# A change to a kernel

A Trainium2 kernel in raw Bass. Each change is traced through the code before it is run; then its result is given, and at the end why.

## The inputs

From the reference program:

~~~python
kernel_name = 'mk_lm_tower_d1_tok_ids1024_r4_8da2a8'
~~~

The reference program's inputs, by name, type and shape:

~~~text
x: int32 [16, 256]
L0_tok_weight: float32 [50257, 256]
L0_tok_lora_A: float32 [50257, 8]
L0_tok_lora_B: float32 [8, 256]
L0_attn_Wattn: float32 [256, 768]
L0_attn_battn: float32 [768]
L0_attn_Wproj: float32 [256, 256]
L0_attn_bproj: float32 [256]
L0_attn_embk: float32 [256, 16]
L0_attn_embv: float32 [256, 16]
L0_ffn_W_in: float32 [2040, 256]
L0_ffn_b_in: float32 [2040]
L0_ffn_W_out: float32 [256, 2040]
~~~

## The kernel

This version passes the check below. Parts that the changes do not touch are left out, as marked.

~~~python
import math
import numpy as np
import concourse.bass as bass
from concourse import mybir
from contextlib import ExitStack
F32 = mybir.dt.float32
BF16 = mybir.dt.bfloat16
F32R = mybir.dt.float32r
U32 = mybir.dt.uint32
ALU = mybir.AluOpType
ACT = mybir.ActivationFunctionType
AX = mybir.AxisListType
P = 128
BATCH, T, C, H = 16, 256, 256, 16
HD = C // H
TOK = BATCH * T
G = 8
GT = TOK // G
TILES = GT // P
GB = GT // T
BH = GB * H
CM = C // P
# ... lines 23 to 26 left out
PAR, DEPTH = 8, 7
WT = 2 * PAR
Q_PARTS = (0, 0, 1, 1, 0, 2)
K_PARTS = (0, 1, 0, 1, 2, 0)
KS = len(Q_PARTS) * HD
MASK = -1e30
SPAN = T + P
BLOCK = 8
JC = 16
QT = T // 4
def need(eng, sem, count):
    if not (isinstance(count, int) and count <= 0):
        eng.wait_ge(sem, count)
def apart(eng, waits_done):
    eng.sem_inc(waits_done, 1)
# ... lines 42 to 50 left out
def beyond(g):
    return isinstance(g, int) and g >= G
def last(g):
    return isinstance(g, int) and g == G - 1
def first(g):
    return isinstance(g, int) and g == 0
# ... lines 57 to 63 left out
def tower_kernel(nc, idx, tok_w, lora_a, lora_b, wattn, battn, vbias, wproj, bproj, embk_rev, embv_pad,
                 w_in, b_in, w_out, ident_in, tree_in, thr_in, out):
    ctx = ExitStack()
    with ctx:
        def sb(name, shape, dt=F32):
            return ctx.enter_context(nc.sbuf_tensor(name, shape, dt))
        def sem(name):
            return ctx.enter_context(nc.semaphore(name))
        def two(name):
            return [sem(f"{name}{n}") for n in range(2)]
        h_d = nc.dram_tensor("h_d", (TOK, C), F32, kind="Internal").ap()
        h2_d = nc.dram_tensor("h2_d", (TOK, C), F32, kind="Internal").ap()
        v_d = nc.dram_tensor("v_d", (TOK, C), F32, kind="Internal").ap()
        qk_d = nc.dram_tensor("qk_d", (2, 3, C, TOK), BF16, kind="Internal").ap()
        y1_d = nc.dram_tensor("y1_d", (C, TOK), F32, kind="Internal").ap()
        y2_d = nc.dram_tensor("y2_d", (C, TOK), F32, kind="Internal").ap()
        ps = ctx.enter_context(nc.psum_tensor("ps", [P, 8, 512], F32))
        def rows(dram, g):
            return dram[bass.ds(g * GT, GT), :].rearrange("(i p) c -> p i c", p=P)
        ident = sb("ident", [P, P])
        small = sb("small", [P, 32])
        consts = sem("consts")
        kb_ready = sem("kb_ready")
        psum_clear = sem("psum_clear")
        CONSTS = 16 * 5
        sp_waited, pool_waited, dve_waited = sem("sp_waited"), sem("pool_waited"), sem("dve_waited")
        idx_sb = sb("idx_sb", [P, TOK // P], mybir.dt.int32)
        idx_g = [sb(f"idx_g{n}", [P, TILES], mybir.dt.int32) for n in range(2)]
        idx_loaded, idx_ready = sem("idx_loaded"), sem("idx_ready")
        stage1 = ExitStack()
        def sb1(name, shape, dt=F32):
            return stage1.enter_context(nc.sbuf_tensor(name, shape, dt))
        w_loaded = sem("w_loaded")
        gathered = two("gathered")
        a_transposed, at_copied, lora_ready, h_made = (sem(n) for n in ("a_transposed", "at_copied", "lora_ready", "h_made"))
# ... lines 99 to 105 stand in the diff
        lb = sb1("lb", [RANK, C])
        staged = [sb1(f"staged{n}", [P, TILES, C]) for n in range(2)]
        staged_a = [sb1(f"staged_a{n}", [P, TILES, RANK]) for n in range(2)]
        at = sb1("at", [RANK, GT])
        h_new = [sb1(f"h_new{n}", [P, TILES, C]) for n in range(2)]
        stats = sb1("stats", [P, TILES, 6])
        mv = sb1("mv", [P, TILES, 2])
        ln = sb1("ln", [P, 4, TILES])
        xn = sb1("xn", [P, TILES, C])
# ... lines 115 to 128 stand in the diff
                ins.then_inc(chain, 1)
                dve.wait_ge(chain, n[0])
            for i in range(TILES):
                ins = nc.vector.bn_stats(st[:, i, :], src[:, i, :])
            link(ins)
            apart(dve, dve_waited)
            for i in range(TILES):
# ... lines 136 to 141 stand in the diff
            link(nc.vector.tensor_tensor(lnt[:, 3, :], lnt[:, 3, :], lnt[:, 0, :], ALU.mult))
            link(nc.vector.tensor_scalar(lnt[:, 3, :], lnt[:, 3, :], -0.5, 1.5, ALU.mult, ALU.add))
            link(nc.vector.tensor_tensor(lnt[:, 2, :], lnt[:, 2, :], lnt[:, 3, :], ALU.mult))
            for i in range(TILES):
                ins = nc.vector.tensor_scalar(dst[:, i, :], src[:, i, :], mvt[:, i, 0:1], lnt[:, 2, i:i + 1],
                                              ALU.subtract, ALU.mult)
            link_last = ins
            link_last.then_inc(done, 1)
# ... lines 150 to 153 left out
        stage1_done = sem("stage1_done")
        att = [sb2(f"att{n}", [P, BH, SPAN]) for n in range(2)]
        q_stack = [sb2(f"q_stack{n}", [KS + 1, BH, T], BF16) for n in range(2)]
        k_stack = sb2("k_stack", [KS, BH, T], BF16)
        r_stack = sb2("r_stack", [KS + 1, SPAN], BF16)
        ekp = sb2("ekp", [HD, 3, T], BF16)
# ... lines 160 to 162 left out
        v_in = [sb2(f"v_in{n}", [P, TILES, C]) for n in range(2)]
# ... lines 164 to 174 left out
        w2_loaded, ek_loaded, ek_split, ek_stacked = sem("w2_loaded"), sem("ek_loaded"), sem("ek_split"), sem("ek_stacked")
        ones_ready = sem("ones_ready")
        q_loaded, v_loaded = two("q_loaded"), two("v_loaded")
        k_loaded, h_loaded = two("k_loaded"), sem("h_loaded")
        att2_full, att2_copied, att1_full, scores_ready = (sem(n) for n in ("att2_full", "att2_copied", "att1_full", "scores_ready"))
        st_full, maxes, max_ready, exp_done, pt_full = (sem(n) for n in ("st_full", "maxes", "max_ready", "exp_done", "pt_full"))
        pt_copied = two("pt_copied")
        y1_full, y1_copied, y1_stored, y2_full, y2_copied, y2_stored = (sem(n) for n in ("y1_full", "y1_copied", "y1_stored", "y2_full", "y2_copied", "y2_stored"))
        yc_loaded, y_summed, inv_ready = sem("yc_loaded"), sem("y_summed"), sem("inv_ready")
# ... lines 184 to 194 stand in the diff
            return stage3.enter_context(nc.sbuf_tensor(name, shape, dt))
        wi = sb3("wi", [P, CM, WT * P])
        wo = sb3("wo", [P, WT, C])
        wo_lo = sb3("wo_lo", [P, WT, C], F32R)
        h3 = [sb3(f"h3_{n}", [P, TILES, C]) for n in range(2)]
# ... lines 200 to 212 left out
        wi_hi = sb3("wi_hi", [P, CM, WT * P], F32R)
        wi_lo = sb3("wi_lo", [P, CM, WT * P], F32R)
        wo_hi = sb3("wo_hi", [P, WT, C], F32R)
# ... lines 216 to 219 left out
        w3_loaded, tree_loaded, tree_ready, w_hi, w_split = (sem(n) for n in ("w3_loaded", "tree_loaded", "tree_ready", "w_hi", "w_split"))
        x_rounded, hi_ready, lo_ready = (sem(n) for n in ("x_rounded", "hi_ready", "lo_ready"))
        h3_loaded, out_stored = two("h3_loaded"), two("out_stored")
        var3, std3, xn3_ready, x3_transposed, xt3_ready = (sem(n) for n in ("var3", "std3", "xn3_ready", "x3_transposed", "xt3_ready"))
        logit_full, dec_ready, acts_ready, reach_full, masked_ready, ffn_full, out_ready = (
# ... lines 225 to 230 stand in the diff
            sp.dma_start(ident[:], ident_in).then_inc(consts, 16)
            sp.dma_start(small[:, 0:6], battn).then_inc(consts, 16)
            sp.dma_start(small[:, 8:8 + WT], b_in).then_inc(consts, 16)
# ... lines 234 to 237 left out
            def store_h(g, half, par):
                sp.wait_ge(h_made, g + 1)
                apart(sp, sp_waited)
                sp.dma_start(rows(h_d, g), h_new[par][:]).then_inc(h_stored[par], 16)
            def store_qkv(g, half, par):
                for u in range(4):
# ... lines 244 to 284 stand in the diff
            sp.dma_start(ek[:, 0, :], embk_rev).then_inc(ek_loaded, 16)
            sp.dma_start(rv[:], bass.AP(embv_pad.tensor, 0, [[HD, P], [HD, T], [1, HD]])).then_inc(w2_loaded, 16)
            sp.dma_start(wp[:], wproj.rearrange("(m p) n -> p m n", p=P)).then_inc(w2_loaded, 16)
            sp.dma_start(bp[:], bproj.to_broadcast([P, C])).then_inc(w2_loaded, 16)
            deep_groups(sp, first1, body1)
            for pair, count in stage1_stored:
                for s in pair:
                    sp.wait_ge(s, count)
            sp.sem_inc(stage1_done, 1)
            def store_y(g):
                sp.wait_ge(y1_copied, 4 * (g + 1))
                apart(sp, sp_waited)
                for q in range(4):
                    dst = y1_d.rearrange("(a q d) t -> q d a t", q=4, d=HD)[q][:, :, bass.ds(g * GT, GT)]
                    sp.dma_start(dst, y1s[32 * q:32 * q + HD, :, :]).then_inc(y1_stored, 16)
                sp.wait_ge(y2_copied, 4 * (g + 1))
                apart(sp, sp_waited)
                for q in range(4):
                    for b in range(GB):
                        dst = y2_d.rearrange("(h d) t -> d h t", d=HD)[:, :, bass.ds(g * GT + b * T + q * QT, QT)]
                        src = y2s[32 * q:32 * q + HD, :, :].rearrange("p (h b) t -> p b h t", b=GB)[:, b]
                        sp.dma_start(dst, src).then_inc(y2_stored, 16)
                sp.wait_ge(y1_stored, 64 * (g + 1))
                apart(sp, sp_waited)
                need(sp, h2_stored, 16 * g)
                apart(sp, sp_waited)
                sp.dma_start(y1c[:], y1_d[:, bass.ds(g * GT, GT)].rearrange("(m p) t -> p m t", p=P)).then_inc(yc_loaded, 16)
                sp.wait_ge(y2_stored, 128 * (g + 1))
                apart(sp, sp_waited)
                sp.dma_start(y2c[:], y2_d[:, bass.ds(g * GT, GT)].rearrange("(m p) t -> p m t", p=P)).then_inc(yc_loaded, 16)
            def load_h1(g):
                sp.wait_ge(y_back, 2 * (g + 1))
                apart(sp, sp_waited)
                sp.dma_start(hin, rows(h_d, g)).then_inc(h_loaded, 16)
            def load_h(g, par):
                need(sp, out_ready, g - 1)
                apart(sp, sp_waited)
                sp.dma_start(h3[par][:], rows(h2_d, g)).then_inc(h3_loaded[par], 16)
            def store_h2(g):
                sp.wait_ge(h2_ready, g + 1)
# ... lines 325 to 331 stand in the diff
                if not first(g):
                    load_h1(g - 1)
                    store_h2(g - 1)
# ... lines 335 to 345 stand in the diff
                load_h(0, 0)
                store_h2(g)
            groups(sp, lambda: None, body2, last2)
            sp.wait_ge(h2_stored, 16 * G)
            def store(g, half, par):
                sp.wait_ge(out_ready, g + 1)
                apart(sp, sp_waited)
                sp.dma_start(rows(out, g), o3[par][:]).then_inc(out_stored[par], 16)
# ... lines 354 to 356 left out
            groups(sp, lambda: None, body3, store)
            for s in out_stored:
# ... lines 359 to 370 stand in the diff
                apart(pool, pool_waited)
                nc.gpsimd.tensor_copy(idx_g[par][:], idx_sb[:, bass.ds(g * TILES, TILES)]).then_inc(idx_ready, 1)
                pool.wait_ge(idx_ready, g + 1)
                apart(pool, pool_waited)
                for i in range(TILES):
                    off = bass.IndirectOffsetOnAxis(ap=idx_g[par][:, i:i + 1].bitcast(U32), axis=0)
                    pool.indirect_dma_start(staged[par][:, i, :], None, tok_w, off).then_inc(gathered[par], 16)
                    pool.indirect_dma_start(staged_a[par][:, i, :], None, lora_a, off).then_inc(gathered[par], 16)
            gather(0, 0, 0)
            gather(1, 0, 1)
# ... lines 381 to 386 stand in the diff
                pool.wait_ge(h_loaded, 16 * (g + 1))
                pool.wait_ge(proj_ready, 2 * (g + 1))
                nc.gpsimd.tensor_tensor(hin, hin, yn[:], ALU.add).then_inc(h2_ready, 1)
# ... lines 390 to 395 left out
        def _(act):
            def copy_at(g):
                act.wait_ge(a_transposed, g + 1)
                nc.scalar.activation(at[:], ps[0:RANK, 0, :], ACT.Copy).then_inc(at_copied, 1)
            def root1(g):
                act.wait_ge(var_ready, g + 1)
                nc.scalar.activation(ln[:, 1, :], ln[:, 0, :], ACT.Sqrt).then_inc(std_ready, 1)
            def round_xt(g, par):
                act.wait_ge(x_transposed, g + 1)
                nc.scalar.activation(xt_hi[par][:], ps[:, 3:5, :], ACT.Copy).then_inc(xt_rounded, 1)
# ... lines 406 to 415 stand in the diff
            def first1():
                copy_at(0)
# ... lines 418 to 421 left out
            def body1(g, half, par):
# ... lines 423 to 429 left out
                back1(g, 2, 4)
            act.wait_ge(consts, CONSTS)
            act.wait_ge(kb_ready, 1)
# ... lines 433 to 445 stand in the diff
                sc, pr = ps[:, 2 + x % 2, :], probs[x % 2]
                h, b = x // GB, x % GB
                nc.scalar.activation(pr[:, 0:P], sc[:, 0:P], ACT.Exp, bias=neg_max[:, x, 0:1],
                                     accum_out=sums[par][:, h, b, 0:1])
                nc.scalar.activation(pr[:, P:SPAN], sc[:, P:SPAN], ACT.Exp, bias=neg_max[:, x, 1:2],
                                     accum_out=sums[par][:, h, b, 1:2]).then_inc(exp_done, 1)
            def copy_pt(g, half, par, x):
                act.wait_ge(pt_full, BH * g + x + 1)
                nc.scalar.activation(att[par][:, x, :], ps[:, 4 + x % 2, 0:SPAN], ACT.Copy).then_inc(pt_copied[0], 1)
            def copy_y1(g, nb):
                act.wait_ge(y1_full, 4 * g + nb + 1)
                need(act, y1_stored, 64 * g)
                nc.scalar.activation(y1s[:, nb, :], ps[:, 6, :], ACT.Copy).then_inc(y1_copied, 1)
# ... lines 459 to 490 stand in the diff
                nc.scalar.activation(ln3[:, 1, :], ln3[:, 0, :], ACT.Sqrt).then_inc(std3, 1)
            def copy_x3(g, par):
                act.wait_ge(x3_transposed, g + 1)
                nc.scalar.activation(x_hi[par][:], ps[:, 0:2, :], ACT.Copy).then_inc(x_rounded, 1)
            def silus(g, p):
                for m in range(2):
                    if m == 0:
                        act.wait_ge(dec_ready, PAR * g + p + 1)
# ... lines 499 to 503 left out
            def high(g, p):
                for m in range(2):
                    act.wait_ge(masked_ready, WT * g + 2 * p + m + 1)
                    need(act, ffn_full, PAR * g + p - 1)
                    nc.scalar.activation(m_hi[p % 2][m][:], masked[p % 2][m][:], ACT.Copy).then_inc(hi_ready, 1)
# ... lines 509 to 524 left out
        def _(dve):
# ... lines 526 to 533 left out
                dve.wait_ge(ek_chain, links[0])
            link(nc.vector.tensor_copy(ekp[:, 0, :], ek[:, 0, :]))
# ... lines 536 to 542 stand in the diff
                for m in range(2):
                    ins = nc.vector.scalar_tensor_tensor(
                        h_new[par][:, 2 * m:2 * m + 2, :], ps[:, 1 + m, :].rearrange("p (i c) -> p i c", i=2), LORA_SCALE,
                        staged[par][:, 2 * m:2 * m + 2, :], ALU.mult, ALU.add)
# ... lines 547 to 561 stand in the diff
            def back1_v(g, half, par, m):
                dve.wait_ge(v_full, 2 * g + m + 1)
                nc.vector.tensor_tensor(v_out[par][:, 2 * m:2 * m + 2, :], ps[:, 7, :].rearrange("p (i c) -> p i c", i=2),
                                            vb[:, :].unsqueeze(1).to_broadcast([P, 2, C]), ALU.add).then_inc(v_copied, 1)
            def first1():
                front1(0, 0, 0)
                dve.wait_ge(wa_rounded, 1)
                nc.vector.tensor_tensor(wa_lo[:], wa[:], wa_hi[:].bitcast(F32), ALU.subtract).then_inc(wa_split, 1)
                low_xt(0, 0)
                front1(1, 0, 1)
            def body1(g, half, par):
                if not beyond(g + 1):
                    low_xt(g + 1, 1 - par)
# ... lines 575 to 582 stand in the diff
                    need(dve, v_stored[1 - par], 16 * (half + par))
            dve.wait_ge(w_loaded, 32)
            dve.wait_ge(psum_clear, 1)
            deep_groups(dve, first1, body1)
            def add(g, half, par, x):
                dve.wait_ge(att1_full, BH * g + x + 1)
                if x == 0:
                    dve.wait_ge(att2_copied, A_USES * (g + 1))
                row = att[par][:, x, :]
                nc.vector.tensor_tensor(row, ps[:, 0, 0:SPAN], row, ALU.add).then_inc(scores_ready, 1)
            def maxima(g, half, par, x):
                dve.wait_ge(st_full, BH * g + x + 1)
                nc.vector.tensor_reduce(neg_max[:, x, :], ps[:, 2 + x % 2, 0:SPAN].rearrange("p (n s) -> p n s", n=3),
                                        AX.X, ALU.max, negate=True).then_inc(maxes, 1)
                dve.wait_ge(maxes, BH * g + x + 1)
                nc.vector.tensor_tensor(neg_max[:, x, 1:2], neg_max[:, x, 1:2], neg_max[:, x, 2:3], ALU.min).then_inc(max_ready, 1)
            def copy_pt(g, half, par, x):
                dve.wait_ge(pt_full, BH * g + x + 1)
                nc.vector.tensor_copy(att[par][:, x, :], ps[:, 4 + x % 2, 0:SPAN]).then_inc(pt_copied[1], 1)
            def copy_y2(g, c):
                dve.wait_ge(y2_full, 4 * g + c + 1)
                need(dve, y2_stored, 128 * g)
                nc.vector.tensor_copy(y2s[:, :, c * JC:(c + 1) * JC],
                                      ps[:, 7 if c % 2 == 0 else 1, :].rearrange("p (j x) -> p x j", x=BH)).then_inc(y2_copied, 1)
            def tail_norm(g, par, a):
# ... lines 608 to 613 left out
                for j in range(2):
                    ins = nc.vector.tensor_tensor(
                        yn[:, 2 * a + j, :].rearrange("p (h d) -> p h d", h=H),
                        ps[:, 7, j * C:(j + 1) * C].rearrange("p (h d) -> p h d", h=H),
                        sums[par][:, :, a, j:j + 1].to_broadcast([P, H, HD]), ALU.mult)
                ins.then_inc(yn_ready, 1)
            def tail_proj(g, a):
# ... lines 621 to 643 stand in the diff
                    cols = slice(2 * P * p, 2 * P * (p + 1))
                    dve.wait_ge(w_hi, p + 1)
                    nc.vector.tensor_tensor(wi_lo[:, :, cols], wi[:, :, cols], wi_hi[:, :, cols].bitcast(F32), ALU.subtract)
                    nc.vector.tensor_tensor(wo_lo[:, 2 * p:2 * p + 2, :], wo[:, 2 * p:2 * p + 2, :],
                                            wo_hi[:, 2 * p:2 * p + 2, :].bitcast(F32), ALU.subtract).then_inc(w_split, 1)
# ... lines 649 to 708 left out
        def _(pe):
# ... lines 710 to 756 left out
            def body1(g, half, par):
# ... lines 758 to 761 left out
                pe.wait_ge(xt_ready, g + 1)
# ... lines 763 to 769 left out
            pe.wait_ge(psum_clear, 1)
            deep_groups(pe, first1, body1)
# ... lines 772 to 796 stand in the diff
                for n in range(3):
                    ins = nc.tensor.transpose(ps[:, 2 + x % 2, n * P:(n + 1) * P], att[par][:, x, n * P:(n + 1) * P], ident[:])
# ... lines 799 to 815 stand in the diff
                pe.wait_ge(*copied(g, x))
                vh = v_in[par]
                nc.tensor.matmul(ps[32 * q:32 * q + HD, 6, b * T:(b + 1) * T], vh[:, 2 * b, h * HD:(h + 1) * HD],
                                 att[par][:, x, 0:T], start=(b == 0), stop=False, skip_group_check=True)
                ins = nc.tensor.matmul(ps[32 * q:32 * q + HD, 6, b * T + P:(b + 1) * T], vh[:, 2 * b + 1, h * HD:(h + 1) * HD],
# ... lines 821 to 845 stand in the diff
                    pe.wait_ge(y2_copied, 4 * (g + 1))
                else:
# ... lines 848 to 861 left out
            def tail_proj(g, a):
                if a == 0:
                    pe.wait_ge(yt_copied, 2 * (g + 1))
                else:
                    pe.wait_ge(proj_ready, 2 * g + 1)
                for i in range(2):
                    for m in range(CM):
                        t = 2 * a + i
                        ins = nc.tensor.matmul(ps[:, 7, i * C:(i + 1) * C], yt[:, m, t * P:(t + 1) * P], wp[:, m, :],
# ... lines 871 to 890 stand in the diff
                        for step, at_steps in ((tail_back, BACK_AT), (tail_yt, YT_PE_AT), (tail_proj, PROJ_AT)):
                            if s in at_steps:
                                step(g - 1, at_steps.index(s))
            def first2():
                for n in range(A_USES):
# ... lines 896 to 903 stand in the diff
            pe.wait_ge(w2_loaded, 48)
            pe.wait_ge(ones_ready, 5)
            pe.wait_ge(ek_stacked, 16 * len(K_PARTS))
# ... lines 907 to 1006 left out
~~~

## The check

Each version is built for the chip and then run in the instruction-level simulator with its race detector on. The run must end, and the outputs must be finite and agree with the reference within bounds. A version can fail by a data race, a semaphore race, a deadlock, NaN or inf, wrong values, a read of memory that it has not written, or a refusal by the build. The simulator fills memory that was never written with NaN and refuses most reads of bytes that still belong to an earlier tile.

## Change 1, to the kernel above

~~~diff
--- before.py
+++ after.py
@@ -99,7 +99,7 @@
         var_ready, std_ready, xn_ready, x_transposed, xt_ready = (sem(n) for n in ("var_ready", "std_ready", "xn_ready", "x_transposed", "xt_ready"))
         qk_full, qk_copied, qk_rest, qk_part2, qk_part3 = (sem(n) for n in ("qk_full", "qk_copied", "qk_rest", "qk_part2", "qk_part3"))
         v_full, v_copied, wa_rounded, wa_split, xt_rounded = (sem(n) for n in ("v_full", "v_copied", "wa_rounded", "wa_split", "xt_rounded"))
-        h_stored, v_stored, parts_stored = two("h_stored"), two("v_stored"), two("parts_stored")
+        h_stored, v_stored, parts_stored = two("h_stored"), two("v_stored"), [sem(f"parts_stored{n}") for n in range(4)]
         dve_chain, ek_chain = sem("dve_chain"), sem("ek_chain")
         wa = sb1("wa", [P, CM, 3 * C])
         vb = sb1("vb", [P, C])
@@ -115,14 +115,13 @@
         wa_hi, wa_lo = sb1("wa_hi", [P, CM, 3 * C], F32R), sb1("wa_lo", [P, CM, 3 * C], F32R)
         xt_hi = [sb1(f"xt_hi{n}", [P, CM, GT], F32R) for n in range(2)]
         xt_lo = [sb1(f"xt_lo{n}", [P, CM, GT], F32R) for n in range(2)]
-        x32 = [sb1(f"x32_{n}", [P, GT]) for n in range(2)]
+        x32 = [sb1(f"x32_{n}", [P, GT]) for n in range(4)]
         rest = [sb1(f"rest{n}", [P, GT]) for n in range(2)]
-        parts = [sb1(f"parts{n}", [P, 3, GT], BF16) for n in range(2)]
+        parts = [sb1(f"parts{n}", [P, 3, GT], BF16) for n in range(4)]
         v_out = [sb1(f"v_out{n}", [P, TILES, C]) for n in range(2)]
-        STAGE1_STORES = None
-        stage1_stored = [(h_stored, 16 * G // 2), (v_stored, 16 * G // 2), (parts_stored, 16 * 2 * G)]
+        stage1_stored = [(h_stored, 16 * G // 2), (v_stored, 16 * G // 2), (parts_stored, 16 * G)]
         LN_LINKS = 7
-        def layer_norm(dve, call, src, st, mvt, lnt, dst, variance, std, done, chain):
+        def layer_norm(dve, call, src, st, mvt, lnt, dst, variance, std, done, chain, between=lambda: None):
             n = [call * LN_LINKS]
             def link(ins):
                 n[0] = n[0] + 1
@@ -136,6 +135,7 @@
                 ins = nc.vector.bn_aggr(mvt[:, i, :], st[:, i, :])
             link(ins)
             nc.vector.tensor_scalar(lnt[:, 0, :], mvt[:, :, 1], EPS, None, ALU.add).then_inc(variance, 1)
+            between()
             dve.wait_ge(std, call + 1)
             link(nc.vector.reciprocal(lnt[:, 2, :], lnt[:, 1, :]))
             link(nc.vector.tensor_tensor(lnt[:, 3, :], lnt[:, 2, :], lnt[:, 2, :], ALU.mult))
@@ -184,11 +184,24 @@
         y_back, yn_ready, yt_full, yt_copied, proj_full, proj_ready, h2_ready, h2_stored = (
             sem(n) for n in ("y_back", "yn_ready", "yt_full", "yt_copied", "proj_full", "proj_ready", "h2_ready", "h2_stored"))
         A_USES = SPAN // JC
-        STEPS = BH + 6
+        Y2_AT = {5 + k: (64 * k // 10, 64 * (k + 1) // 10) for k in range(10)}
+        Y2_COPY_AT = (8, 10, 13, 15)
         A_AT = {}
         for n in range(A_USES):
-            A_AT.setdefault(16 + n * (STEPS - 17) // A_USES, []).append(n)
-        BACK_AT, YT_PE_AT, YT_AT, PROJ_AT = (24, 26), (28, 30), (29, 31), (32, 34)
+            A_AT.setdefault(16 + n * 16 // A_USES, []).append(n)
+        BACK_AT, YT_PE_AT, YT_AT, PROJ_AT = (21, 23), (25, 27), (26, 28), (29, 31)
+        COPIES = [0 if x < BH // 2 else 1 for x in range(BH)]
+        def copied(g, x):
+            if x < 0:
+                return copied(g - 1, x + BH)
+            e = COPIES[x]
+            return pt_copied[e], COPIES.count(e) * g + COPIES[:x + 1].count(e)
+        def a_bank(g, n):
+            return n % 2 if first(g) else 1
+        def lagged(g, par, s, lag):
+            if s >= lag:
+                return [] if beyond(g) else [(g, par, s - lag)]
+            return [] if first(g) else [(g - 1, 1 - par, s - lag + BH)]
         stage2.close()
         stage3 = ExitStack()
         def sb3(name, shape, dt=F32):
@@ -225,6 +238,18 @@
             sem(n) for n in ("logit_full", "dec_ready", "acts_ready", "reach_full", "masked_ready", "ffn_full", "out_ready"))
         chain3 = sem("chain3")
         block = ctx.enter_context(nc.Block())
+        def start_q(eng, g, par):
+            for n, p in enumerate(Q_PARTS):
+                src = qk_d[0, p, :, bass.ds(g * GT, GT)].rearrange("(h d) t -> d h t", d=HD)
+                dst = q_stack[par][n * HD:(n + 1) * HD, :, :]
+                eng.dma_start(dst.rearrange("d (h b) t -> d h (b t)", h=H), src).then_inc(q_loaded[par], 16)
+        def start_v(eng, g, par):
+            eng.dma_start(v_in[par][:], rows(v_d, g)).then_inc(v_loaded[par], 16)
+        def start_k(eng, g, part):
+            for n, p in enumerate(K_PARTS):
+                src = qk_d[1, p, part * C // 2:(part + 1) * C // 2, bass.ds(g * GT, GT)].rearrange("(h d) t -> d h t", d=HD)
+                dst = k_stack[n * HD:(n + 1) * HD, part * BH // 2:(part + 1) * BH // 2, :]
+                eng.dma_start(dst.rearrange("d (h b) t -> d h (b t)", h=H // 2), src).then_inc(k_loaded[part], 16)
         @block.sync
         def _(sp):
             sp.dma_start(idx_sb[:], idx).then_inc(idx_loaded, 16)
@@ -244,41 +269,25 @@
                     sp.wait_ge(qk_part3, 4 * g + u + 1)
                     apart(sp, sp_waited)
                     dst = qk_d[u // 2, :, (u % 2) * P:(u % 2 + 1) * P, bass.ds(g * GT, GT)]
-                    sp.dma_start(dst.rearrange("n p t -> p n t"), parts[u % 2][:]).then_inc(parts_stored[u % 2], 16)
+                    sp.dma_start(dst.rearrange("n p t -> p n t"), parts[u][:]).then_inc(parts_stored[u], 16)
                 sp.wait_ge(v_copied, 2 * (g + 1))
                 apart(sp, sp_waited)
                 sp.dma_start(rows(v_d, g), v_out[par][:]).then_inc(v_stored[par], 16)
             def body1(g, half, par):
                 if not beyond(g + 2):
                     store_h(g + 2, half + 1, par)
-                if last(g):
-                    load_first()
                 store_qkv(g, half, par)
-            def load_q(g, par):
+            def load_q(g, par, half):
+                sp.wait_ge(att1_full, BH * (g - 1)) if not isinstance(g, int) else None
+                apart(sp, sp_waited)
+                start_q(sp, g, par)
                 need(sp, y1_full, 4 * (g - 1))
-                for n, p in enumerate(Q_PARTS):
-                    src = qk_d[0, p, :, bass.ds(g * GT, GT)].rearrange("(h d) t -> d h t", d=HD)
-                    dst = q_stack[par][n * HD:(n + 1) * HD, :, :]
-                    sp.dma_start(dst.rearrange("d (h b) t -> d h (b t)", h=H), src).then_inc(q_loaded[par], 16)
-                sp.dma_start(v_in[par][:], rows(v_d, g)).then_inc(v_loaded[par], 16)
+                apart(sp, sp_waited)
+                start_v(sp, g, par)
             def load_k(g, part):
-                if not first(g):
-                    sp.wait_ge(att1_full, BH * (g - 1) + BH // 2 * (part + 1))
-                    apart(sp, sp_waited)
-                for n, p in enumerate(K_PARTS):
-                    src = qk_d[1, p, part * C // 2:(part + 1) * C // 2, bass.ds(g * GT, GT)].rearrange("(h d) t -> d h t", d=HD)
-                    dst = k_stack[n * HD:(n + 1) * HD, part * BH // 2:(part + 1) * BH // 2, :]
-                    sp.dma_start(dst.rearrange("d (h b) t -> d h (b t)", h=H // 2), src).then_inc(k_loaded[part], 16)
-            def load_first():
-                sp.wait_ge(parts_stored[0], 32)
-                sp.wait_ge(parts_stored[1], 32)
-                sp.wait_ge(v_stored[0], 16)
-                load_q(0, 0)
-                load_k(0, 0)
-                load_k(0, 1)
-                sp.wait_ge(ek_split, 1)
-                for n, part in enumerate(K_PARTS):
-                    sp.dma_start(r_stack[n * HD:(n + 1) * HD, 0:T], ekp[:, part, :]).then_inc(ek_stacked, 16)
+                sp.wait_ge(att1_full, BH * (g - 1) + BH // 2 * (part + 1))
+                apart(sp, sp_waited)
+                start_k(sp, g, part)
             def first1():
                 store_h(0, 0, 0)
                 store_h(1, 0, 1)
@@ -325,7 +334,7 @@
                 apart(sp, sp_waited)
                 sp.dma_start(rows(h2_d, g), hin).then_inc(h2_stored, 16)
             def body2(g, half, par):
-                load_q(g + 1, 1 - par)
+                load_q(g + 1, 1 - par, half + par)
                 if not first(g):
                     store_y(g - 1)
                 load_k(g + 1, 0)
@@ -335,11 +344,11 @@
                 load_k(g + 1, 1)
             def last2(g, half, par):
                 store_y(g - 1)
-                load_h1(g - 1)
-                store_h2(g - 1)
                 sp.wait_ge(y2_full, 4 * (G - 1))
                 sp.dma_start(wi[:], w_in.rearrange("(m p) n -> p m n", p=P)).then_inc(w3_loaded, 16)
                 sp.dma_start(wo[:], w_out.rearrange("(m p) n -> p m n", p=P)).then_inc(w3_loaded, 16)
+                load_h1(g - 1)
+                store_h2(g - 1)
                 store_y(g)
                 load_h1(g)
                 sp.dma_start(treef[:], tree_in).then_inc(tree_loaded, 16)
@@ -359,12 +368,6 @@
                 sp.wait_ge(s, 16 * G // 2)
         @block.gpsimd
         def _(pool):
-            for n in range(2):
-                nc.gpsimd.memset(q_stack[n][KS:KS + 1, :, :], 1.0).then_inc(ones_ready, 1)
-            nc.gpsimd.memset(r_stack[0:KS, T:SPAN], 0.0).then_inc(ones_ready, 1)
-            nc.gpsimd.memset(r_stack[KS:KS + 1, 0:T], 0.0).then_inc(ones_ready, 1)
-            nc.gpsimd.memset(r_stack[KS:KS + 1, T:SPAN], MASK).then_inc(ones_ready, 1)
-            pool.wait_ge(ones_ready, 5)
             pool.wait_ge(idx_loaded, 16)
             def gather(g, half, par):
                 need(pool, h_made, g - 1)
@@ -381,6 +384,22 @@
             with pool.Fori(0, 3) as i:
                 gather(i * 2 + 2, i + 1, 0)
                 gather(i * 2 + 3, i + 1, 1)
+            pool.wait_ge(gathered[1], 32 * TILES * G // 2)
+            for n in range(2):
+                nc.gpsimd.memset(q_stack[n][KS:KS + 1, :, :], 1.0).then_inc(ones_ready, 1)
+            nc.gpsimd.memset(r_stack[0:KS, T:SPAN], 0.0).then_inc(ones_ready, 1)
+            nc.gpsimd.memset(r_stack[KS:KS + 1, 0:T], 0.0).then_inc(ones_ready, 1)
+            nc.gpsimd.memset(r_stack[KS:KS + 1, T:SPAN], MASK).then_inc(ones_ready, 1)
+            for s in parts_stored:
+                pool.wait_ge(s, 16)
+            pool.wait_ge(v_stored[0], 16)
+            start_q(pool, 0, 0)
+            start_v(pool, 0, 0)
+            start_k(pool, 0, 0)
+            start_k(pool, 0, 1)
+            pool.wait_ge(ek_split, 1)
+            for n, part in enumerate(K_PARTS):
+                pool.dma_start(r_stack[n * HD:(n + 1) * HD, 0:T], ekp[:, part, :]).then_inc(ek_stacked, 16)
             def tail(g):
                 pool.wait_ge(yc_loaded, 32 * (g + 1))
                 nc.gpsimd.tensor_tensor(y1c[:], y1c[:], y2c[:], ALU.add).then_inc(y_summed, 1)
@@ -406,10 +425,10 @@
             def back1(g, u0, u1):
                 for u in range(u0, u1):
                     act.wait_ge(qk_full, 4 * g + u + 1)
-                    need(act, qk_part3, 4 * g + u - 1)
-                    need(act, parts_stored[u % 2], 16 * (2 * g + u // 2))
+                    need(act, qk_part3, 4 * g + u - 3)
+                    need(act, parts_stored[u], 16 * g)
                     bias = small[:, u:u + 1] if u < 2 else small[:, 4 + u:5 + u]
-                    for dst in (x32[u % 2][:], parts[u % 2][:, 0, :]):
+                    for dst in (x32[u][:], parts[u][:, 0, :]):
                         ins = nc.scalar.activation(dst, ps[:, 5 + u % 2, :], ACT.Identity, bias=bias,
                                                    scale=1.0 if u < 2 else QK_SCALE)
                     ins.then_inc(qk_copied, 1)
@@ -433,13 +452,12 @@
             act.wait_ge(w_loaded, 32)
             nc.scalar.activation(wa_hi[:], wa[:], ACT.Copy).then_inc(wa_rounded, 1)
             deep_groups(act, first1, body1)
-            act.wait_ge(stage1_done, 1)
             def copy_att2(g, half, par, n):
                 if n == 0:
                     need(act, y2_full, 4 * (g - 1))
                 act.wait_ge(att2_full, A_USES * g + n + 1)
                 nc.scalar.activation(att[par][:, :, n * JC:(n + 1) * JC],
-                                     ps[:, 1, :].rearrange("p (j x) -> p x j", x=BH), ACT.Copy).then_inc(att2_copied, 1)
+                                     ps[:, a_bank(g, n), :].rearrange("p (j x) -> p x j", x=BH), ACT.Copy).then_inc(att2_copied, 1)
             def exps(g, half, par, x):
                 act.wait_ge(max_ready, BH * g + x + 1)
                 need(act, pt_full, BH * g + x - 1)
@@ -459,32 +477,49 @@
             def tail_yt(g, m):
                 act.wait_ge(yt_full, 2 * g + m + 1)
                 nc.scalar.activation(yt[:, m, :], ps[:, 7, :], ACT.Copy).then_inc(yt_copied, 1)
+            def y1_done(g, s):
+                if s >= 13 and (s - 13) % BLOCK == 0:
+                    copy_y1(g, (s - 13) // BLOCK)
+                if s == 5 and not first(g):
+                    copy_y1(g - 1, 3)
+            def pairs(g, par, s):
+                for gg, pp, x in lagged(g, par, s, 2):
+                    exps(gg, 0, pp, x)
+                for gg, pp, x in lagged(g, par, s, 3):
+                    if COPIES[x] == 0:
+                        copy_pt(gg, 0, pp, x)
             def attention(g, half, par, following):
-                for s in range(STEPS):
-                    if s >= 13 and (s - 13) % BLOCK == 0:
-                        copy_y1(g, (s - 13) // BLOCK)
-                    if 0 <= s - 2 < BH:
-                        exps(g, half, par, s - 2)
-                    if 0 <= s - 3 < BH // 2:
-                        copy_pt(g, half, par, s - 3)
+                for s in range(BH):
+                    y1_done(g, s)
+                    pairs(g, par, s)
                     if following:
                         for n in A_AT.get(s, ()):
                             copy_att2(g + 1, half + par, 1 - par, n)
                     if not first(g) and s in YT_AT:
                         tail_yt(g - 1, YT_AT.index(s))
             def first2():
+                for s, count in ((qk_full, 4 * G), (v_full, 2 * G), (xt_ready, G), (h_stored[0], 8 * G), (h_stored[1], 8 * G)):
+                    act.wait_ge(s, count)
                 for n in range(A_USES):
                     copy_att2(0, 0, 0, n)
+                act.wait_ge(stage1_done, 1)
             def last2(g, half, par):
                 attention(g, half, par, False)
+                for s in range(5):
+                    pairs(g + 1, 1 - par, s)
                 act.wait_ge(w3_loaded, 32)
                 act.wait_ge(att1_full, BH * G)
-                for p in range(PAR):
-                    cols = slice(2 * P * p, 2 * P * (p + 1))
-                    nc.scalar.activation(wi_hi[:, :, cols], wi[:, :, cols], ACT.Copy)
-                    nc.scalar.activation(wo_hi[:, 2 * p:2 * p + 2, :], wo[:, 2 * p:2 * p + 2, :], ACT.Copy).then_inc(w_hi, 1)
+                for p in range(2):
+                    round_w(p)
+                copy_y1(g, 3)
+                for p in range(2, PAR):
+                    round_w(p)
                 tail_yt(g, 0)
                 tail_yt(g, 1)
+            def round_w(p):
+                cols = slice(2 * P * p, 2 * P * (p + 1))
+                nc.scalar.activation(wi_hi[:, :, cols], wi[:, :, cols], ACT.Copy)
+                nc.scalar.activation(wo_hi[:, 2 * p:2 * p + 2, :], wo[:, 2 * p:2 * p + 2, :], ACT.Copy).then_inc(w_hi, 1)
             groups(act, first2, lambda g, half, par: attention(g, half, par, True), last2)
             def root3(g):
                 act.wait_ge(var3, g + 1)
@@ -536,7 +571,7 @@
             link(nc.vector.tensor_tensor(ek[:, 1, :], ek[:, 0, :], ekp[:, 0, :], ALU.subtract))
             link(nc.vector.tensor_copy(ekp[:, 1, :], ek[:, 1, :]))
             nc.vector.tensor_tensor(ekp[:, 2, :], ek[:, 1, :], ekp[:, 1, :], ALU.subtract).then_inc(ek_split, 1)
-            def front1(g, half, par):
+            def front1(g, half, par, between=lambda: None):
                 dve.wait_ge(gathered[par], 32 * TILES * (half + 1))
                 dve.wait_ge(lora_ready, g + 1)
                 need(dve, h_stored[par], 16 * half)
@@ -547,15 +582,16 @@
                 ins.then_inc(h_made, 1)
                 dve.wait_ge(h_made, g + 1)
                 need(dve, x_transposed, g)
-                layer_norm(dve, g, h_new[par], stats, mv, ln, xn, var_ready, std_ready, xn_ready, dve_chain)
+                layer_norm(dve, g, h_new[par], stats, mv, ln, xn, var_ready, std_ready, xn_ready, dve_chain,
+                           between)
             def back1(g, half, par, u0, u1):
                 for u in range(u0, u1):
                     dve.wait_ge(qk_copied, 4 * g + u + 1)
-                    nc.vector.tensor_tensor(rest[u % 2][:], x32[u % 2][:], parts[u % 2][:, 0, :], ALU.subtract).then_inc(qk_rest, 1)
+                    nc.vector.tensor_tensor(rest[u % 2][:], x32[u][:], parts[u][:, 0, :], ALU.subtract).then_inc(qk_rest, 1)
                     dve.wait_ge(qk_rest, 4 * g + u + 1)
-                    nc.vector.tensor_copy(parts[u % 2][:, 1, :], rest[u % 2][:]).then_inc(qk_part2, 1)
+                    nc.vector.tensor_copy(parts[u][:, 1, :], rest[u % 2][:]).then_inc(qk_part2, 1)
                     dve.wait_ge(qk_part2, 4 * g + u + 1)
-                    nc.vector.tensor_tensor(parts[u % 2][:, 2, :], rest[u % 2][:], parts[u % 2][:, 1, :], ALU.subtract).then_inc(qk_part3, 1)
+                    nc.vector.tensor_tensor(parts[u][:, 2, :], rest[u % 2][:], parts[u][:, 1, :], ALU.subtract).then_inc(qk_part3, 1)
             def low_xt(g, par):
                 dve.wait_ge(xt_rounded, g + 1)
                 nc.vector.tensor_tensor(xt_lo[par][:], ps[:, 3:5, :], xt_hi[par][:].bitcast(F32), ALU.subtract).then_inc(xt_ready, 1)
@@ -575,8 +611,9 @@
                 back1_v(g, half, par, 0)
                 back1(g, half, par, 0, 1)
                 if not beyond(g + 2):
-                    front1(g + 2, half + 1, par)
-                back1(g, half, par, 1, 2)
+                    front1(g + 2, half + 1, par, lambda: back1(g, half, par, 1, 2))
+                else:
+                    back1(g, half, par, 1, 2)
                 back1_v(g, half, par, 1)
                 back1(g, half, par, 2, 4)
                 if not beyond(g + 1):
@@ -621,23 +658,29 @@
                 dve.wait_ge(proj_full, 2 * g + a + 1)
                 nc.vector.tensor_tensor(yn[:, 2 * a:2 * a + 2, :], ps[:, 7, :].rearrange("p (i c) -> p i c", i=2),
                                         bp[:, :].unsqueeze(1).to_broadcast([P, 2, C]), ALU.add).then_inc(proj_ready, 1)
+            def pairs(g, par, s):
+                for gg, pp, x in lagged(g, par, s, 1):
+                    maxima(gg, 0, pp, x)
+                for gg, pp, x in lagged(g, par, s, 3):
+                    if COPIES[x] == 1:
+                        copy_pt(gg, 0, pp, x)
             def attention(g, half, par):
-                for s in range(STEPS):
-                    if s < BH:
-                        add(g, half, par, s)
-                    if not first(g) and s in (4, 8, 12, 16):
-                        copy_y2(g - 1, s // 4 - 1)
-                    if 0 <= s - 1 < BH:
-                        maxima(g, half, par, s - 1)
-                    if BH // 2 <= s - 3 < BH:
-                        copy_pt(g, half, par, s - 3)
+                for s in range(BH):
+                    add(g, half, par, s)
+                    if not first(g) and s in Y2_COPY_AT:
+                        copy_y2(g - 1, Y2_COPY_AT.index(s))
+                    pairs(g, par, s)
                     if not first(g):
                         if s - 1 in BACK_AT:
                             tail_norm(g - 1, 1 - par, BACK_AT.index(s - 1))
                         if s - 1 in PROJ_AT:
                             tail_proj(g - 1, PROJ_AT.index(s - 1))
+                if not first(g):
+                    tail_proj(g - 1, 1)
             def last2(g, half, par):
                 attention(g, half, par)
+                for s in range(5):
+                    pairs(g + 1, 1 - par, s)
                 for c in range(4):
                     copy_y2(g, c)
                 for p in range(PAR):
@@ -772,25 +815,28 @@
             def relative_keys(g, half, par, n):
                 if n == 0:
                     pe.wait_ge(q_loaded[par], 16 * len(Q_PARTS) * (half + 1))
-                need(pe, att2_copied, A_USES * g + n)
+                if first(g):
+                    need(pe, att2_copied, n - 1)
+                else:
+                    pe.wait_ge(att2_copied, A_USES * g + n)
                 if n == 0:
                     need(pe, y2_copied, 4 * (g - 1))
                 for j in range(JC):
                     col = n * JC + j
                     u = col if col < T else col - T
                     t = col if col < T else col - P
-                    ins = nc.tensor.matmul(ps[:, 1, j * BH:(j + 1) * BH], r_stack[:, T - 1 - u:T - 1 - u + P],
+                    ins = nc.tensor.matmul(ps[:, a_bank(g, n), j * BH:(j + 1) * BH], r_stack[:, T - 1 - u:T - 1 - u + P],
                                            q_stack[par][:, :, t], start=True, stop=True)
                 ins.then_inc(att2_full, 1)
             def keys(g, half, par, x):
                 if x % (BH // 2) == 0:
                     pe.wait_ge(k_loaded[x // (BH // 2)], 16 * len(K_PARTS) * (g + 1))
+                if first(g) and x == 0:
+                    pe.wait_ge(att2_copied, A_USES)
                 need(pe, scores_ready, BH * g + x)
                 nc.tensor.matmul(ps[:, 0, 0:T], k_stack[:, x, 0:P], q_stack[par][0:KS, x, :], start=True, stop=True)
                 nc.tensor.matmul(ps[:, 0, T:SPAN], k_stack[:, x, P:T], q_stack[par][0:KS, x, P:T],
                                  start=True, stop=True).then_inc(att1_full, 1)
-            def copied(g, x):
-                return pt_copied[x // (BH // 2)], BH // 2 * g + x % (BH // 2) + 1
             def to_rows(g, half, par, x):
                 pe.wait_ge(scores_ready, BH * g + x + 1)
                 need(pe, exp_done, BH * g + x - 1)
@@ -799,17 +845,15 @@
                 ins.then_inc(st_full, 1)
             def to_columns(g, half, par, x):
                 pe.wait_ge(exp_done, BH * g + x + 1)
-                if x >= 2:
+                if x >= 2 or not first(g):
                     pe.wait_ge(*copied(g, x - 2))
-                else:
-                    need(pe, pt_copied[1], BH // 2 * g)
                 for n in range(3):
                     ins = nc.tensor.transpose(ps[:, 4 + x % 2, n * P:(n + 1) * P], probs[x % 2][:, n * P:(n + 1) * P], ident[:])
                 ins.then_inc(pt_full, 1)
             def values(g, half, par, x):
                 h, b = x // GB, x % GB
                 q = h % 4
-                if x == 0:
+                if x == 0 and half is not None:
                     pe.wait_ge(v_loaded[par], 16 * (half + 1))
                 if x % BLOCK == 0:
                     need(pe, y1_copied, 4 * g + x // BLOCK)
@@ -821,25 +865,27 @@
                                        att[par][:, x, T:SPAN], start=False, stop=True, skip_group_check=True)
                 if x % BLOCK == BLOCK - 1:
                     ins.then_inc(y1_full, 1)
-            def relative_values(g, par, c, j0, j1):
-                if j0 == 0:
-                    if c == 0:
+            def relative_values(g, par, j0, j1):
+                for n in range(j0, j1):
+                    c, j = n // JC, n % JC
+                    if n == 0:
+                        for e in range(2):
+                            pe.wait_ge(pt_copied[e], COPIES.count(e) * (g + 1))
                         need(pe, proj_ready, 2 * g)
-                    elif c == 1:
+                    elif n == JC:
                         pe.wait_ge(att2_copied, A_USES * (g + 1 if last(g) else g + 2))
-                    else:
+                    elif j == 0:
                         pe.wait_ge(y2_copied, 4 * g + c - 1)
-                for j in range(j0, j1):
                     for q in range(4):
-                        t = q * QT + c * JC + j
+                        t = q * QT + n
                         o = ps[32 * q:32 * q + HD, 7 if c % 2 == 0 else 1, j * BH:(j + 1) * BH]
                         ins = nc.tensor.matmul(o, rv[:, T - 1 - t, :], att[par][:, :, t], start=(j == 0), stop=(t < P),
                                                skip_group_check=True)
                         if t >= P:
                             ins = nc.tensor.matmul(o, rv[:, T - 1 - (t - P), :], att[par][:, :, t + P], start=False, stop=True,
                                                    skip_group_check=True)
-                if j1 == JC:
-                    ins.then_inc(y2_full, 1)
+                    if j == JC - 1:
+                        ins.then_inc(y2_full, 1)
             def tail_back(g, a):
                 if a == 0:
                     pe.wait_ge(y_summed, g + 1)
@@ -871,20 +917,19 @@
                                                start=(m == 0), stop=(m == CM - 1))
                 ins.then_inc(proj_full, 1)
             def attention(g, half, par, following):
-                for s in range(STEPS):
+                for s in range(BH):
                     more = A_AT.get(s, ()) if following else ()
-                    if s < BH:
-                        keys(g, half, par, s)
-                    if 0 <= s - 1 < BH:
-                        to_rows(g, half, par, s - 1)
+                    keys(g, half, par, s)
+                    for gg, pp, x in lagged(g, par, s, 1):
+                        to_rows(gg, None, pp, x)
                     for n in more[:1]:
                         relative_keys(g + 1, half + par, 1 - par, n)
-                    if 0 <= s - 3 < BH:
-                        to_columns(g, half, par, s - 3)
-                    if not first(g) and s < 16:
-                        relative_values(g - 1, 1 - par, s // 4, s % 4 * 4, s % 4 * 4 + 4)
-                    if 0 <= s - 5 < BH:
-                        values(g, half, par, s - 5)
+                    for gg, pp, x in lagged(g, par, s, 3):
+                        to_columns(gg, None, pp, x)
+                    for gg, pp, x in lagged(g, par, s, 5):
+                        values(gg, half if s >= 5 else None, pp, x)
+                    if not first(g) and s in Y2_AT:
+                        relative_values(g - 1, 1 - par, *Y2_AT[s])
                     for n in more[1:]:
                         relative_keys(g + 1, half + par, 1 - par, n)
                     if not first(g):
@@ -896,8 +941,12 @@
                     relative_keys(0, 0, 0, n)
             def last2(g, half, par):
                 attention(g, half, par, False)
-                for c in range(4):
-                    relative_values(g, par, c, 0, JC)
+                for s in range(5):
+                    for lag, step in ((1, to_rows), (3, to_columns), (5, values)):
+                        for gg, pp, x in lagged(g + 1, 1 - par, s, lag):
+                            if gg == g:
+                                step(g, None, par, x)
+                relative_values(g, par, 0, 4 * JC)
                 for step in (tail_back, tail_yt, tail_proj):
                     step(g, 0)
                     step(g, 1)
~~~

### Trace

1. Hunks in order.
- `parts_stored` becomes four semaphores; `x32` and `parts` become four buffers each; store totals change.
- `layer_norm` gains `between`.
- New tables are `Y2_AT`, `Y2_COPY_AT`, `COPIES`, `a_bank` and `lagged`; `A_AT` and `copied` are changed; `STEPS` goes.
- `start_q`, `start_v` and `start_k` are shared. SP loses `load_first`; `load_q` and `load_k` wait differently; `last2` is reordered.
- Pool's memsets move after the gathers, and Pool does the group 0 loads and `ek_stacked`.
- ACT: `back1` counts change; `stage1_done` moves from before `copy_att2` to after the 24 copies of `first2`; attention is software-pipelined across groups.
- DVE: `between`, lagged pairs, moved y2 copies.
- PE: `relative_keys` uses banks 0 and 1 for group 0; lagged steps; `relative_values` is indexed by n.

2. Sizes: GT=512, TILES=4, GB=2, BH=32, A_USES=24. `A_AT` covers steps 16 to 31 (n=23 gives 16+15=31). `Y2_AT` covers steps 5 to 14, n from 0 to 63.

3. Are the four part buffers guarded? ACT writes `parts[u]` after `parts_stored[u]` reaches 16·g and `qk_part3` reaches 4g+u-3, which is group g-1's part u. DVE then has no reader left on `x32[u]`. One store per u per group gives 16·G in the end, matching `stage1_stored`. Closed.

4. Could `between` deadlock? `var_ready` is incremented before `between()`. `back1(..., 1, 2)` waits for `qk_copied`, which ACT can produce before or after `root1`; neither side waits in a circle on the printed lines. ACT's body1 order is left out.

5. Pipelined attention. PE step s runs keys(s), rows(s-1), columns(s-3), values(s-5). `copied(g, -1)` is `copied(g-1, 31)`, which is 16(g-1)+16 on `pt_copied[1]`: DVE's count after x=31. ACT copies x<16 and DVE the rest, so the counts agree. `values` x=0 at step 5 needs `y1_copied` 4g; ACT's step 5 begins with `copy_y1(g-1, 3)`, whose `y1_full` came at PE step 4. Nothing circles.

6. y2 chunks: c=0 ends at step 7, c=1 at 9, c=2 at 12, c=3 at 14; DVE copies at 8, 10, 13, 15. The c=2 start at step 10 needs copy 0 (step 8), and c=3 at step 12 needs copy 1 (step 10). `relative_keys(g+1)` at step 16 needs `y2_copied` 4g, met at step 15. The last projection on DVE (29, 31, read as s-1) runs at step 30 and after the loop.

7. Bank 0 for group 0: n=2 waits for `att2_copied` 1, and `keys` x=0 of the first group waits for all 24. Ordered.

8. Loads: Pool's `q_loaded[0]` gives 96 before SP's `load_q(2)`, which waits for `att1_full` 32, past PE's wait. `load_k(1, 0)` waits for 16. `load_q(1)` writes the unused `q_stack[1]`. DMA completion is carried by semaphores, as the Trainium skill's DMA page demands. No mixed increments appear.

9. What did the moved `stage1_done` protect? `att` (2 × 49152 bytes) is the first visible stage 2 buffer, and the stages reuse the same space. Stage 1 in order: `wa` 0–6144, `vb` 6144–7168, `lb`, `staged`, `staged_a`, `at`, `h_new` up to 26880, small buffers, `xn` to 31168, `wa_hi` and `wa_lo` to 43456, `xt_hi` to 51648, then `xt_lo`, `x32`, `rest`, `parts`, `v_out` up to 92608. This takes addresses as stacked in order; lines 150 to 153 are left out, but "stage2.close()" followed by stage3 shows the pattern. All of stage 1 lies under `att`, so `q_stack` and the others do not touch it, which lets Pool write them early.

10. `copy_att2(0,0,0,n)` writes `att[0]`, bytes 0–49152. Its new waits are `qk_full` 32, `v_full` 16, `xt_ready` 8 and both `h_stored` 64. Readers under it include `wa_hi`, `wa_lo`, `xt_hi`, `at`, `lb` and `xn` by PE, closed by `qk_full` and `v_full`; `staged`, `ln` and `stats` by DVE before `xt_ready` 8; `h_new` by DMA, closed by `h_stored`. `vb` is read by DVE in `back1_v`: `vb[:, :].unsqueeze(1)...`, then `v_copied`.

11. Is the last `back1_v(7, ..., 1)` ordered before the write? It starts after `v_full` 16, the very count ACT waits for, and ends in `v_copied` 16. ACT does not wait for `v_copied`. `xt_ready` 8 came from `low_xt(7)` in body1(6), earlier on DVE. ACT's `back1` for group 7 waits at most for `qk_part3` 28, group 6. `h_stored` is older.

12. Could PE carry the order through `att2_full`? `relative_keys(0)` waits for `q_loaded[0]` (Pool, after group 0's stores), `ones_ready`, `w2_loaded`, `ek_stacked`: none follows group 7's `v_copied`. Reuse of bank 7 can need `v_copied` 15 before the second v half, but 16 has no later v matmul. PE's stage 1 body is left out; nothing printed of PE waits for 16. SP does wait for `v_stored`, hence `stage1_done`, yet ACT meets that only after the 24 copies.

13. Bytes meet at once: row x=4 of `att[0]` starts at 4·1536=6144, so n=0 writes 6144–6208, `vb` columns 0 to 15. The Trainium skill's overview says engines run in parallel and are ordered only through semaphores. On a slow DVE, v of the last group would be biased by score terms. Timing may usually favour DVE, but no edge says so.

14. Later places: `wi` and `wo` (32 KiB) land in `att[0]` after `y2_full` 28, the last reader for group 6. `round_w` placement depends on left-out stage 3 lines.

15. Weighing: counts and banks of the pipelining close. The unordered pair is ACT's first `att[0]` copy against DVE's last read of `vb`; a detector that goes by ordering should report it at the stage 1 to 2 boundary, ahead of anything else. The forecast is a data race, with some doubt from the unseen lines and from the likely timing.

Verdict before the run: it fails with a data race (chance of passing: 35 in 100).

### Result

The version failed with a data race.

~~~text
RaceCondition: Single-core race (core 0)
WRITE(att0) without proper synchronization with prior op READ(vb) which is DVE instruction #281, but this WRITE is only synchronized with DVE instructions through #274.
Prior Instruction I-3424 : DVE TensorTensor wait:S[v_full]>=16 out=[dt.float32@v_out1_set+512:[[1024, 128], [1, 512]]] in=[dt.float32@ps_set+3584:[[4096, 128], [1, 512]], dt.float32@vb_set:[[256, 128], [0, 2], [1, 256]]] op=AluOpType.add  update:S[v_copied]++1
Current Instruction I-1203 : ACT Activation wait:S[att2_full]>=1 out=[dt.float32@att0_set:[[12288, 128], [384, 32], [1, 16]]] in=[dt.float32@ps_set:[[4096, 128], [1, 32], [32, 16]], 0, 1, 0] func=ActivationFunctionType.Copy  update:S[att2_copied]++1
~~~

## Trying a fix

Steps 10 to 13 found this: DVE #281, waiting for `v_full` 16, reads `vb` while ACT's first `copy_att2` writes `att0`; ACT is synchronized with DVE only through #274. `first2` must also wait for `v_copied` 16, the increment of that read.

~~~diff
--- before.py
+++ after.py
@@ -499,5 +499,5 @@
                         tail_yt(g - 1, YT_AT.index(s))
             def first2():
-                for s, count in ((qk_full, 4 * G), (v_full, 2 * G), (xt_ready, G), (h_stored[0], 8 * G), (h_stored[1], 8 * G)):
+                for s, count in ((qk_full, 4 * G), (v_full, 2 * G), (v_copied, 2 * G), (xt_ready, G), (h_stored[0], 8 * G), (h_stored[1], 8 * G)):
                     act.wait_ge(s, count)
                 for n in range(A_USES):
~~~

`v_copied` rises twice per group and ends at 16, so `2 * G` covers the last `vb` read and no later increment exists. ACT has issued its stage 1 work by then, so DVE can reach that increment without ACT's copies. `x32`, `rest`, `parts` and `v_out` lie above 49152, outside `att[0]`. The remaining risk is a second race in stage 3 overlays or left-out lines, which the first report could have hidden. Chance of passing: 84 in 100.

The patched version stopped with an error in the simulator.

~~~text
RuntimeError: Attempt to update semaphore #150 k_loaded0 but it's being used by a software dma
~~~

### A second try, on top of the first

The race on `vb` is no longer reported; an error that it hid now shows. Semaphore #150, `k_loaded0`, is in use by a software DMA when another update is attempted. Change 1 issues `start_k(pool, 0, 0)` from Pool, whose DMAs are software ones, while SP's `load_k(g + 1, 0)` increments the same `k_loaded[0]` through the hardware queue. `k_loaded[1]`, `q_loaded[0]` and `v_loaded[0]` are shared likewise; `ek_stacked` has only Pool's printed DMAs. Each load semaphore needs one kind of DMA. Issuing group 0's loads from SP in the last stage 1 group, behind group 0's stores, cures all four and keeps every count. Separate semaphores would change PE's waits for all groups. Step 8 missed this.

~~~diff
--- before.py
+++ after.py
@@ -277,4 +277,12 @@
                 if not beyond(g + 2):
                     store_h(g + 2, half + 1, par)
+                if last(g):
+                    for s in parts_stored:
+                        sp.wait_ge(s, 16)
+                    sp.wait_ge(v_stored[0], 16)
+                    start_q(sp, 0, 0)
+                    start_v(sp, 0, 0)
+                    start_k(sp, 0, 0)
+                    start_k(sp, 0, 1)
                 store_qkv(g, half, par)
             def load_q(g, par, half):
@@ -391,11 +399,4 @@
             nc.gpsimd.memset(r_stack[KS:KS + 1, 0:T], 0.0).then_inc(ones_ready, 1)
             nc.gpsimd.memset(r_stack[KS:KS + 1, T:SPAN], MASK).then_inc(ones_ready, 1)
-            for s in parts_stored:
-                pool.wait_ge(s, 16)
-            pool.wait_ge(v_stored[0], 16)
-            start_q(pool, 0, 0)
-            start_v(pool, 0, 0)
-            start_k(pool, 0, 0)
-            start_k(pool, 0, 1)
             pool.wait_ge(ek_split, 1)
             for n, part in enumerate(K_PARTS):
~~~

All printed increments of `q_loaded`, `v_loaded` and `k_loaded` now come from SP, with totals of 96, 16 and 48 per group unchanged. The place is where the original `load_first` stood, and the four `parts_stored` waits and `v_stored[0]` cover group 0's data. No circle arises, since those stores are older than group 7. The run stopped early in stage 2, so a later race in the pipelined attention or the stage 3 overlays may still be hidden. Chance of passing: 73 in 100.

The patched version passed the check.

The run confirms that both reported faults are gone from the patched version, which was not run on a chip. The patch cures them: `v_copied` 16 follows the read of `vb`, and it makes the kept `v_full` wait redundant. Given up are Pool's group 0 q, v and k loads, which SP issues again; Pool keeps the `ek_stacked` DMAs. The second try gave a wrong count for `k_loaded`: `K_PARTS` has six entries, so each of its two semaphores rises by 96 per group, not 48. That total is unchanged, as the try says. Neither hunk of the second try was run without the other.

## Why change 1 failed

The rule that decides the race, stated by the message, is that a write needs an ordering with the prior read of those bytes; `v_full` 16 reports the producer of the v half and not its reader. In the kernel before the change, `act.wait_ge(stage1_done, 1)` stood before these copies, and SP raises it only after the `v_stored` totals, which follow `v_copied`. The Trainium skill's overview calls unsynchronised concurrent access a real hazard, so the result on a chip could be wrong if DVE lags; not run.

The second rule comes from the simulator's error: a semaphore that a software DMA uses refuses an update of another kind. The message does not name the updater; by the printed code it is SP's hardware DMA in `load_k(1, 0)`. Further software DMAs may share the semaphore, as the six of `ek_stacked` do. Before the change, SP issued group 0's loads too, in `load_first`, so every printed increment of those load semaphores came from one queue. What a chip would do with the mixed increments was not run.

The trace in hindsight. The forecast of a data race was right. Steps 10, 11 and 13 decided it, and they hold. The result settles the doubt about the unseen allocation as far as the overlap of `vb` and `att[0]` goes (steps 9 and 13), and the one about an edge in PE's left-out body (step 12). Step 8 is false where it says "No mixed increments appear": it counted the increments of `q_loaded[0]` from Pool and from SP, but not the kind of DMA that makes them. The race hid that fault, which the trace did not name. Step 4 rested on ACT's left-out body1, and step 14 on left-out stage 3 lines and an assumed stage 3 base; the patched version passed with both as they stand.

To carry over. When a stage-wide wait is replaced by a list of finer ones so that a new stage may overwrite old buffers, list every last reader of the overlapped bytes and check that the count waited for is raised by that reader or by something ordered after it, as `stage1_done` was, and not only by the producer that starts it. When DMAs move to another engine, check also who else increments their semaphores: the simulator refuses one that software and hardware DMAs share.
